# A change to a kernel

A Trainium2 kernel in raw Bass. Each change is traced through the code before it is run; then its result is given, and at the end why.

## The inputs

From the reference program:

~~~python
kernel_name = 'mk_perceiver_d2_seqx_r4_71cb23'
~~~

The reference program's inputs, by name, type and shape:

~~~text
x: float32 [2, 256, 256]
ctx_512: float32 [2, 4096, 128]
L0_xattn_Wq: float32 [256, 256]
L0_xattn_Wkv: float32 [512, 128]
L0_xattn_Wo: float32 [256, 256]
L0_attn_conv_w: float32 [256, 1, 4]
L0_attn_conv_b: float32 [256]
L0_attn_A: float32 [256, 16]
L0_attn_Bp_w: float32 [16, 256]
L0_attn_Bp_b: float32 [16]
L0_attn_Cp_w: float32 [16, 256]
L0_attn_Cp_b: float32 [16]
L0_attn_D: float32 [256]
L0_attn_gate_w: float32 [256, 256]
L0_attn_gate_b: float32 [256]
L0_attn_out_w: float32 [256, 256]
L0_attn_out_b: float32 [256]
L0_attn_ln_g: float32 [256]
L0_attn_ln_b: float32 [256]
L0_ffn_w_freq_real: float32 [256, 256]
L0_ffn_w_freq_imag: float32 [256, 256]
L0_ffn_bias: float32 [256]
L1_xattn_Wq: float32 [256, 256]
L1_xattn_bq: float32 [256]
L1_xattn_Wk: float32 [128, 256]
L1_xattn_bk: float32 [256]
L1_xattn_Wv: float32 [128, 256]
L1_xattn_bv: float32 [256]
L1_attn_wq: float32 [256, 256]
L1_attn_bq: float32 [256]
L1_attn_wk: float32 [256, 256]
L1_attn_bk: float32 [256]
L1_attn_wv: float32 [256, 256]
L1_attn_bv: float32 [256]
L1_attn_wo: float32 [256, 256]
L1_attn_bo: float32 [256]
L1_ffn_W1: float32 [8, 1024, 256]
L1_ffn_W2: float32 [8, 256, 1024]
L1_ffn_Wr: float32 [8, 256]
~~~

## The kernel

This version passes the check below. Parts that the changes do not touch are left out, as marked.

~~~python
from contextlib import ExitStack
import numpy as np
import concourse.bass as bass
from concourse import mybir
F32 = mybir.dt.float32
F32R = mybir.dt.float32r
U32 = mybir.dt.uint32
ALU = mybir.AluOpType
ACT = mybir.ActivationFunctionType
AX = mybir.AxisListType
P = 128
B, L, D = 2, 256, 256
T = B * L
NT = T // P
QT = L // P
KF = D // P
S, LAT = 4096, 128
H, DH = 16, 16
SCALE = DH ** -0.5
EPS = 1e-5
NST, TAPS = 16, 4
E, F = 8, 1024
# ... lines 23 to 25 left out
GH = 4
NG = B * H // GH
KT = S // P
CK = 1024
NC = S // CK
PK = 512
NPC = B * S // PK
RB = 3 * DH
RS = 2 * RB
VW = GH * (DH + 1)
# ... lines 36 to 43 stand in the diff
    ctx = ExitStack()
    with ctx:
        def sb(name, shape, dt=F32):
            return ctx.enter_context(nc.sbuf_tensor(name, shape, dt))
        def sem(name):
            return ctx.enter_context(nc.semaphore(name))
        ps = ctx.enter_context(nc.psum_tensor("ps", [P, 8, 512], F32))
        k_stack = sb("k_stack", [P, 2, 2, S], F32R)
        qm_stack = sb("qm_stack", [P, 2, 2, 2 * L], F32R)
        qe_stack = sb("qe_stack", [P, 2, 2, 2 * L], F32R)
        k_hi = sb("k_hi", [P, 2, 2, PK], F32R)
        k_lo = sb("k_lo", [P, 2, 2, PK], F32R)
# ... lines 56 to 61 left out
        q_hi = k_stack[:, 1, 0, 0:2 * T].rearrange("p (c t) -> p c t", c=2)
        q_lo = k_stack[:, 1, 0, 2 * T:4 * T].rearrange("p (c t) -> p c t", c=2)
# ... lines 64 to 66 left out
        xnT = sb("xnT", [P, KF, T])
# ... lines 68 to 70 left out
        rstd = sb("rstd", [P, NT])
# ... lines 72 to 92 stand in the diff
        OB, LG, LB, FB, BV1, BV5, BO5, BQ5R = range(len(ROWS))
# ... lines 94 to 106 left out
        o_raw = carve(NG + 1, L)
# ... lines 108 to 113 stand in the diff
        uf = carve(2, KF, D)
        assert off[0] <= 2 * KT * VW + PRING * 512 + (NG + 1) * L
        off[0] = 2 * KT * VW + PRING * 512 + (NG + 1) * L
# ... lines 117 to 163 left out
        oT5 = carve(KF, T)
# ... lines 165 to 186 left out
        iota5, iota6 = iota_t[:, :], iota_t[:, 0:E]
        umask3 = sb("umask3", [HU, H, TOPU])
        umask = sb("umask", [HU, 8])
# ... lines 190 to 197 stand in the diff
            if name not in sems:
                sems[name] = ctx.enter_context(nc.semaphore(name))
            return sems[name]
        block = ctx.enter_context(nc.Block())
        def f32(v):
            return v.bitcast(F32)
        def scaled_rows(v, n):
            return v.unsqueeze(1).to_broadcast([P, n, D])
        @block.sync
        def _(sp):
# ... lines 208 to 273 stand in the diff
                    sp.wait_ge(s("mx_ready"), (g + 1) * UNITS)
                    load_q(qm_stack, "qm_in", g + 2, par)
                    for c in range(NC):
                        sp.wait_ge(s("s_ready"), 2 * KT * g + 2 * (KT // NC) * (c + 1))
                        load_k(g + 2, par, c)
                    load_q(qe_stack, "qe_in", g + 2, par)
                    sp.wait_ge(s("pv_done"), KT * (g + 1) + 2)
                    load_v(g + 2, par)
            for b in range(B):
                if b == 0:
                    sp.wait_ge(s("y2_ready"), 1)
                else:
                    sp.wait_ge(s("oc_ready"), 1)
                sp.dma_start(ctxT, a["ctxT"][:, b * S:(b + 1) * S]).then_inc(s("c4_in"), 16)
                sp.dma_start(ctxN, a["ctx"][b].rearrange("(k p) l -> p k l", p=P)).then_inc(s("c4_in"), 16)
# ... lines 289 to 293 left out
            sp.wait_ge(s("a5_done"), 1)
            for e in range(2):
                load_expert(e, e)
            with sp.Fori(0, E // 2 - 1) as i:
                for par in range(2):
                    sp.wait_ge(s("y_ready"), NT * (2 * i + par + 1) + NT)
                    load_expert(2 * i + par + 2, par)
            sp.wait_ge(s("x_done"), 1)
            sp.dma_start(a["out"].rearrange("(j p) f -> p j f", p=P), X[:, :, :]).then_inc(s("out_done"), 16)
            sp.wait_ge(s("out_done"), 16)
        @block.gpsimd
        def _(pool):
            steps = [0]
            def step(ins):
                steps[0] += 1
                ins.then_inc(s("pool_step"), 1)
                pool.wait_ge(s("pool_step"), steps[0])
# ... lines 311 to 315 left out
            onezero(ident[:, :], [(ALU.is_equal, 0, [[-1, P]], 1)])
# ... lines 317 to 331 stand in the diff
            step(pool.memset(head_ones, 1.0))
            hv = head_ones.rearrange("p (g c) -> p g c", g=4)
            step(pool.affine_select(out=hv, in_=hv, compare_op=ALU.is_equal, fill=0.0, base=-DH,
# ... lines 335 to 346 left out
            onezero(bd5[:, :, :].rearrange("p c (h u) -> p c h u", u=TOPU),
                    [(ALU.is_ge, 0, [[P, KF], [-DH, H], [0, TOPU]], 1),
# ... lines 349 to 357 stand in the diff
                for c in range(KF):
# ... lines 359 to 368 left out
            for k in range(16):
# ... lines 370 to 374 left out
                pool.tensor_tensor(qm5[:, k % 4, :, :], q.unsqueeze(1).to_broadcast([P, 4, P]),
                                   head_mask[:, 4 * (hq % 2):4 * (hq % 2) + 4].unsqueeze(2).to_broadcast([P, 4, P]),
# ... lines 377 to 445 stand in the diff
                        act.wait_ge(s("s_ready"), 2 * KT * g + 2 * st + bk + 1)
                        act.wait_ge(s("pv_done"), KT * g + st + 1)
# ... lines 448 to 458 stand in the diff
                    exp_pass(2 * i + par, par)
            for par in range(2):
# ... lines 461 to 473 stand in the diff
            for c in range(KF):
                act.wait_ge(s("gate_mm"), c + 1)
                act.activation(gate[:, c, :], ps[:, c, :], ACT.Silu, bias=vecs[:, GB, c:c + 1]
                               ).then_inc(s("gate_ready"), 1)
            for n in range(NST):
# ... lines 479 to 481 left out
                act.activation(c_bc[:, n % 2, :], ps[:, 2 + n % 2, :], ACT.Copy).then_inc(s("c_bc_ready"), 1)
# ... lines 483 to 529 left out
        def _(pe):
            def mm(out, lhsT, rhs, start=True, stop=True):
                return pe.matmul(out, lhsT, rhs, start=start, stop=stop, skip_group_check=True)
            pe.sem_inc(s("pv_done"), 2)
            pe.sem_inc(s("y_ready"), NT)
            def transpose_xn(k):
                pe.wait_ge(s("ln_xn"), TURNS[k])
                for c in range(KF):
                    for j in range(NT):
                        ins = pe.transpose(ps[:, 6 + c, j * P:(j + 1) * P], xn[:, j, c * P:(c + 1) * P], ident[:, :])
# ... lines 540 to 553 stand in the diff
                    n = 0
                    for wi, ti in terms[r]:
                        for c in range(KF):
                            ins = mm(ps[:, r, m * D:(m + 1) * D], wf[:, wi, c, m * P:(m + 1) * P], dft[:, ti, c, :],
# ... lines 558 to 563 stand in the diff
                for r in range(2):
                    for c in range(KF):
                        ins = mm(ps[:, 2, m * D:(m + 1) * D], dft[:, 3 + r, c, m * P:(m + 1) * P], uf[:, r, c, :],
# ... lines 567 to 595 stand in the diff
                q0 = (j % 2) * L + qt * P
                for hf in range(2):
                    k0 = c * CK + hf * 512
                    ins = mm(ps[:, 2 * (un % 2) + hf, :], qm_stack[0:RS, par, j // 2, q0:q0 + P],
                             k_stack[0:RS, par, j // 2, k0:k0 + 512])
                ins.then_inc(s("mx_ready"), 1)
            def grp(g, par):
                if isinstance(g, int):
                    return g // 2 + 1
                return loads[0]
            loads = [None]
            def max_turn(g):
                pe.wait_ge(s("nm_ready"), g + 1)
                for c in range(8):
                    ins = mm(ps[0:1, c // 4, (c % 4) * P:(c % 4 + 1) * P], nm_t[:, c:c + 1], ident_r[:, :])
# ... lines 611 to 617 stand in the diff
                    for ab in range(2):
                        ins = mm(ps[:, 4 + bk, ab * L:(ab + 1) * L],
                                 k_stack[0:RS + 1, par, bk, st * P:(st + 1) * P],
                                 qe_stack[0:RS + 1, par, bk, ab * L:(ab + 1) * L])
                    ins.then_inc(s("s_ready"), 1)
            def values(g, par, st):
                if st == 0:
                    pe.wait_ge(s(f"vs_in{par}"), 16 * grp(g, par))
# ... lines 626 to 632 left out
            def units_at(st):
                lo = min(UNITS, (st * UNITS + 27) // 28)
                hi = min(UNITS, ((st + 1) * UNITS + 27) // 28)
                return range(lo, hi)
            def group_pass(g, par, following, load_now, load_next):
                for st in range(KT):
# ... lines 639 to 644 left out
                    if following:
                        loads[0] = load_next
                        for un in units_at(st):
                            max_unit(g + 1, 1 - par, un)
                            if un == UNITS - 1:
# ... lines 650 to 661 stand in the diff
                group_pass(2 * i, 0, True, i + 1, i + 1)
                group_pass(2 * i + 1, 1, True, i + 1, i + 2)
            group_pass(NG - 2, 0, True, NG // 2, NG // 2)
            group_pass(NG - 1, 1, False, NG // 2, NG // 2)
            pe.wait_ge(s("o_evac"), NG + 2)
            pe.wait_ge(s("masks_ready"), 1)
            for g in range(NG):
                if g >= 2:
                    pe.wait_ge(s("o_norm"), g - 1)
                mm(ps[:, g % 2, 0:L], head_ones, o_raw[:, g + 1, :]).then_inc(s("o_sums"), 1)
            pe.wait_ge(s("wo_in"), 16 * GH)
            for j in range(NT):
                b = j // QT
                pe.wait_ge(s("o_norm"), 4 * (b + 1))
                for g in range(4):
                    ins = mm(ps[:, 2 + j // 2, (j % 2) * D:(j % 2 + 1) * D], o_n[:, 4 * b + g, (j % 2) * P:(j % 2 + 1) * P],
# ... lines 678 to 684 stand in the diff
                ins.then_inc(s("gate_mm"), 1)
# ... lines 686 to 691 left out
            def add_states(n):
                for c in range(KF):
                    k = KF * n + c
                    pe.wait_ge(s("hc_ready"), k + 1)
                    mm(ps[:, 4 + c, :], ident[:, :], hc[:, k % 4, :], n == 0, n == NST - 1).then_inc(s("hc_used"), 1)
            for n in range(NST):
                if n >= 2:
                    pe.wait_ge(s("b_used"), n - 1)
                mm(ps[:, n % 2, :], sel_n[:, n:n + 1].to_broadcast([64, P]), bc_hl[:, :]).then_inc(s("b_ready"), 1)
# ... lines 701 to 714 left out
            for j in range(NT):
                for c in range(KF):
                    ins = mm(ps[:, j // 2, (j % 2) * D:(j % 2 + 1) * D], xnT[:, c, j * P:(j + 1) * P], m_dft[:, c, :],
# ... lines 718 to 724 stand in the diff
                ins.then_inc(s("q1_mm"), 1)
# ... lines 726 to 735 left out
            for b in range(B):
# ... lines 737 to 780 left out
                for qt in range(QT):
# ... lines 782 to 798 stand in the diff
            for k in range(16):
# ... lines 800 to 848 left out
                ins.then_inc(s("oT5_mm"), 1)
# ... lines 850 to 860 stand in the diff
            ins.then_inc(s("r_mm"), 1)
            pe.wait_ge(s("r_copied"), 1)
            with pe.Fori(0, E // 2) as i:
# ... lines 864 to 881 left out
        def _(dve):
            steps = [0]
            def step(ins):
# ... lines 885 to 891 stand in the diff
                return ps[:, bank:bank + 2, :].rearrange("p a (b d) -> p (a b) d", d=D)
            def layernorm(k, src, transposed=True):
# ... lines 894 to 909 left out
# ... lines 910 to 917 stand in the diff
                dve.tensor_tensor(q_lo[:, c, :], ps[:, 4 + c, :], f32(q_hi[:, c, :]), ALU.subtract
                                  ).then_inc(s("q_lo_ready"), 1)
            dve.wait_ge(s("m_mm"), 1)
# ... lines 921 to 938 stand in the diff
                    dve.wait_ge(s("mx_ready"), UNITS * g + un + 1)
                    dve.tensor_reduce(mxp[:, 2 * j + qt, c:c + 1],
                                      ps[:, 2 * (un % 2):2 * (un % 2) + 2, :].rearrange("p a b -> p (a b)"),
                                      AX.X, ALU.max).then_inc(s("mx_used"), 1)
                dve.wait_ge(s("mx_used"), UNITS * (g + 1) + 2)
                dve.tensor_reduce(nm_t[:, :], mxp, AX.X, ALU.max, negate=True).then_inc(s("nm_ready"), 1)
# ... lines 945 to 951 stand in the diff
            max_pass(NG - 1, 1)
            for g in range(NG):
# ... lines 954 to 960 left out
            for c in range(KF):
                step(dve.memset(xpad[:, c, :, 0:TAPS - 1], 0.0))
            dve.wait_ge(s("ln_tr"), 2)
# ... lines 964 to 971 stand in the diff
                step(dve.tensor_scalar(cv, xpad[:, c, :, 0:L], conv_w[:, c, 0:1], vecs[:, CB, c:c + 1],
                                       ALU.mult, ALU.add))
                for t in range(1, TAPS):
# ... lines 975 to 1008 left out
            for c in range(KF):
                step(dve.scalar_tensor_tensor(yT[:, c, :], u[:, c, :], vecs[:, DD, c:c + 1], ps[:, 4 + c, :],
# ... lines 1011 to 1017 stand in the diff
            layernorm(2, xn, transposed=False)
            step(dve.tensor_tensor(xn[:, :, :], xn[:, :, :], scaled_rows(rows[:, LG, :], NT), ALU.mult))
            step(dve.tensor_tensor(X[:, :, :], X[:, :, :], scaled_rows(rows[:, LB, :], NT), ALU.add))
# ... lines 1021 to 1036 left out
            for b in range(B):
# ... lines 1038 to 1047 left out
                dve.tensor_tensor(nm4f.unsqueeze(2), qb, mx4[:, :, 5:6], ALU.subtract).then_inc(s("nm4_cols"), 1)
# ... lines 1049 to 1123 left out
            dve.sem_inc(s("a5_done"), 1)
# ... lines 1125 to 1127 left out
            dve.tensor_copy(r6.rearrange("p a b -> p (a b)"), ps[:, 4, 0:NT * E]).then_inc(s("r_copied"), 1)
            dve.wait_ge(s("r_copied"), 1)
            step(dve.tensor_reduce(c6[:, :, 0:1], r6, AX.X, ALU.max))
            dve.tensor_tensor(r6, r6, c6[:, :, 0:1].to_broadcast([P, NT, E]), ALU.subtract).then_inc(s("r_ready"), 1)
# ... lines 1132 to 1159 left out
            dve.wait_ge(s("y_used"), NT * E + NT)
            dve.sem_inc(s("x_done"), 1)
_LAYOUT = {
    "x": ("x", lambda v: v.reshape(T, D)),
    "ctx": ("ctx_512", lambda v: v),
    "ctxT": ("ctx_512", lambda v: v.transpose(2, 0, 1).reshape(LAT, B * S)),
# ... lines 1166 to 1191 stand in the diff
    w = 2 * np.pi * ((k[:, None] * k[None, :]) % D) / D
    c, sn = np.cos(w), np.sin(w)
    return np.stack([c, sn, -sn, c / D, sn / D]).astype(np.float32)
def kernel(**inputs):
# ... lines 1196 to 1198 left out
    arrays, a = {}, {}
    for name, (source, layout) in _LAYOUT.items():
        arrays[f"in_{name}"] = np.ascontiguousarray(layout(np.asarray(inputs[source])))
# ... lines 1202 to 1207 stand in the diff
    a["out"] = nc.dram_tensor("out", (T, D), F32, kind="ExternalOutput").ap()
# ... lines 1209 to 1211 left out
~~~

## The check

Each version is built for the chip and then run in the instruction-level simulator with its race detector on. The run must end, and the outputs must be finite and agree with the reference within bounds. A version can fail by a data race, a semaphore race, a deadlock, NaN or inf, wrong values, a read of memory that it has not written, or a refusal by the build. The simulator fills memory that was never written with NaN and refuses most reads of bytes that still belong to an earlier tile.

## Change 1, to the kernel above

~~~diff
--- before.py
+++ after.py
@@ -36,8 +36,13 @@
 UNITS = 32
 PRING = 4
 TURNS = {0: 1, 1: 2, 3: 3, 4: 4, 5: 5, 6: 6}
-CRED = 16 * 12
+CRED = 16 * 3
+LOADQ, LOADK = 16 * 6, 16 * 3
 VECS = ("L0_attn_conv_b", "L0_attn_D", "L0_attn_gate_b", "L1_xattn_bq", "L1_xattn_bk", "L1_attn_bq", "L1_attn_bk")
+PACK = (("L0_attn_gate_w", D), ("L0_attn_out_w", D), ("L0_attn_Bp_w", NST), ("L0_attn_Cp_w", NST), ("L0_attn_Bp_w", NST),
+        ("L0_attn_Cp_w", NST), ("L1_xattn_Wq", D), ("L1_xattn_Wk", LAT), ("L1_attn_wq", D), ("L1_attn_wk", D),
+        ("L1_attn_wv", D), ("L1_attn_wo", D), ("L1_ffn_Wr", E), ("L0_attn_conv_w", TAPS), ("L0_attn_A", NST))
+AS_IS = ("L1_xattn_Wq", "L0_attn_conv_w", "L0_attn_A")
 ROWS = ("L0_attn_out_b", "L0_attn_ln_g", "L0_attn_ln_b", "L0_ffn_bias", "L1_xattn_bv", "L1_attn_bv", "L1_attn_bo",
         "L1_attn_bq")
 def perceiver(nc, a):
@@ -72,21 +77,22 @@
         w_a = sb("w_a", [P, KF, D])
         w_kv = sb("w_kv", [P, 2 * D])
         w_o = sb("w_o", [P, NG // B, D])
-        w_gate = sb("w_gate", [P, KF, D])
-        w_out = sb("w_out", [P, KF, D])
-        bc_w = sb("bc_w", [P, KF, 64])
+        w_all = sb("w_all", [P, KF, sum(n for _, n in PACK)])
+        col = [0]
+        def packed(*names):
+            n = sum(w for _, w in names)
+            v = w_all[:, :, col[0]:col[0] + n]
+            col[0] += n
+            return v
+        w_gate, w_out, bc_w, w_q1, w_k1 = (packed(*PACK[i:j]) for i, j in ((0, 1), (1, 2), (2, 6), (6, 7), (7, 8)))
+        w5 = [packed(PACK[i]) for i in range(8, 12)]
+        w_r, conv_w, a_log = (packed(PACK[i]) for i in range(12, 15))
         bc_b = sb("bc_b", [64, 1])
-        conv_w = sb("conv_w", [P, KF, TAPS])
         vecs = sb("vecs", [P, len(VECS), KF])
-        a_log = sb("a_log", [P, KF, NST])
         a_dec = sb("a_dec", [P, KF, NST])
         rows = sb("rows", [P, len(ROWS), D])
         m_dft = sb("m_dft", [P, KF, D])
-        w_q1 = sb("w_q1", [P, KF, D])
-        w_k1 = sb("w_k1", [P, KF, LAT])
         w_v1 = sb("w_v1", [P, D])
-        w5 = sb("w5", [P, 4, KF, D])
-        w_r = sb("w_r", [P, KF, E])
         head_mask = sb("head_mask", [P, 8])
         arena = sb("arena", [P, 13568])
         CB, DD, GB, BQ1, BK1, BQ5, BK5 = range(len(VECS))
@@ -108,6 +114,7 @@
         cx = carve(2, PK)
         v_stage = carve(2, NG // B, PK // P, VW)
         mxp = carve(8, NC)
+        k_full = o_raw[:, 0:NG, :].rearrange("p g l -> p (g l)").rearrange("p (r k f) -> p r k f", r=2, k=2)
         off[0] = 0
         dft = carve(5, KF, D)
         wf = carve(2, KF, D)
@@ -190,8 +197,8 @@
         sel_e = sb("sel_e", [2 * H, B, HU])
         bd5 = sb("bd5", [P, KF, HU])
         bdT5 = sb("bdT5", [HU, D])
-        qd = nc.dram_tensor("q_parts", [NG, 2, GH * DH, L], F32, kind="Internal").ap()
-        kd = nc.dram_tensor("k_parts", [NG, 2, GH * DH, S], F32, kind="Internal").ap()
+        qd = nc.dram_tensor("q_parts", [2, NG, GH * DH, L], F32, kind="Internal").ap()
+        kd = nc.dram_tensor("k_parts", [2, NG, GH * DH, S], F32, kind="Internal").ap()
         vd = nc.dram_tensor("v_parts", [NG, P, KT, VW], F32, kind="Internal").ap()
         sems = {}
         def s(name):
@@ -208,66 +215,77 @@
             for par in range(2):
                 sp.sem_inc(s(f"st_out{par}"), CRED)
             sp.dma_start(X[:, :, :], a["x"].rearrange("(j p) f -> p j f", p=P)).then_inc(s("x_in"), 16)
-            sp.dma_start(w_kv[:, :], a["wkvT"]).then_inc(s("w0_in"), 16)
+            sp.dma_start(w_kv[:, :], a["wkvT"]).then_inc(s("wkv_in"), 16)
             sp.dma_start(w_a[:, :, :], a["wqT"].rearrange("(c p) n -> p c n", p=P)).then_inc(s("w0_in"), 16)
             for n in range(2):
                 sp.dma_start(cx[:, n, :], a["ctxT"][:, n * PK:(n + 1) * PK]).then_inc(s(f"cx_in{n}"), 16)
-            sp.wait_ge(s("q_hi_ready"), KF)
-            sp.wait_ge(s("q_lo_ready"), KF)
-            for g in range(NG):
-                b, c, r = g // 4, (g % 4) // 2, 64 * (g % 2)
-                for i, part in enumerate((q_hi, q_lo)):
-                    sp.dma_start(qd[g, i], f32(part[r:r + 64, c, b * L:(b + 1) * L])).then_inc(s("q_out"), 16)
             def load_ctx(n, par):
                 sp.dma_start(cx[:, par, :], a["ctxT"][:, bass.ds(n * PK, PK)]).then_inc(s(f"cx_in{par}"), 16)
             def store_parts(b, nb, n, par):
-                sp.wait_ge(s("kl_done"), 2 * n + 2 + 4)
-                sp.wait_ge(s("v_done"), 2 * n + 2 + 4)
-                for g in range(4):
-                    for i, part in enumerate((k_hi, k_lo)):
-                        sp.dma_start(kd[b * 4 + g, i, :, bass.ds(nb * PK, PK)],
-                                     f32(part[64 * (g % 2):64 * (g % 2) + 64, par, g // 2, :])
-                                     ).then_inc(s(f"st_out{par}"), 16)
-                for g in range(4):
-                    sp.dma_start(vd[b * 4 + g, :, bass.ds(nb * 4, 4), :],
-                                 v_stage[:, par, g, :, :]).then_inc(s(f"st_out{par}"), 16)
-            for b in range(B):
-                with sp.Fori(0, 4 if b == 0 else 3) as i:
-                    for par in range(2):
-                        n = (i + 4 * b) * 2 + par
-                        sp.wait_ge(s("kv_ready"), 4 * n + 4)
-                        load_ctx(n + 2, par)
-                        store_parts(b, i * 2 + par, n, par)
-            for par in range(2):
-                store_parts(1, 6 + par, NPC - 2 + par, par)
+                sp.wait_ge(s("kl_done"), 2 * n + 2)
+                sp.wait_ge(s("v_done"), 2 * n + 2 + 2)
+                for i, part in enumerate((k_hi, k_lo)):
+                    sp.dma_start(kd[i, 4 * b:4 * b + 4, :, bass.ds(nb * PK, PK)].rearrange(
+                        "(c g) r k -> (g r) c k", g=2), f32(part[:, par, :, :])).then_inc(s(f"st_out{par}"), 16)
+                sp.dma_start(vd[4 * b:4 * b + 4, :, bass.ds(nb * 4, 4), :].rearrange("g p k v -> p g k v"),
+                             v_stage[:, par, :, :, :]).then_inc(s(f"st_out{par}"), 16)
             def load_q(buf, name, g, par):
                 for ab in range(2):
                     for blk, hl in enumerate((0, 0, 1)):
-                        r = ab * RB + blk * DH
-                        src = qd[bass.ds(g, 1), hl].rearrange("g (r a d) q -> d (g r) a q", a=2, d=DH)[:, :, ab, :]
+                        r = blk * 2 * DH + ab * DH
+                        src = qd[hl, bass.ds(g, 1)].rearrange("g (r a d) q -> d (g r) a q", a=2, d=DH)[:, :, ab, :]
                         sp.dma_start(f32(buf[r:r + DH, par, :, ab * L:(ab + 1) * L]), src).then_inc(s(f"{name}{par}"), 16)
             def load_k(g, par, c):
-                for ab in range(2):
-                    for blk, hl in enumerate((0, 1, 0)):
-                        r = ab * RB + blk * DH
-                        src = kd[bass.ds(g, 1), hl, :, c * CK:(c + 1) * CK].rearrange(
-                            "g (r a d) k -> d (g r) a k", a=2, d=DH)[:, :, ab, :]
-                        sp.dma_start(f32(k_stack[r:r + DH, par, :, c * CK:(c + 1) * CK]), src
-                                     ).then_inc(s(f"ks_in{par}{c}"), 16)
+                for blk, hl in enumerate((0, 1, 0)):
+                    src = kd[hl, bass.ds(g, 1), :, c * CK:(c + 1) * CK].rearrange("g (r d) k -> d (g r) k", d=2 * DH)
+                    sp.dma_start(f32(k_stack[blk * 2 * DH:(blk + 1) * 2 * DH, par, :, c * CK:(c + 1) * CK]), src
+                                 ).then_inc(s(f"ks_in{par}{c}"), 16)
             def load_v(g, par):
                 sp.dma_start(v_grp[:, par, :, :], vd[bass.ds(g, 1)].rearrange("g p k v -> p (g k) v")
                              ).then_inc(s(f"vs_in{par}"), 16)
-            sp.wait_ge(s("q_out"), 16 * 2 * NG)
+            def chunk_traffic(b, nb, par, last=False):
+                n = b * NPC // B + nb
+                if not last:
+                    sp.wait_ge(s("kv_ready"), 4 * n + 4)
+                    load_ctx(n + 2, par)
+                store_parts(b, nb, n, par)
+            for i in range(NC):
+                for par in range(2):
+                    chunk_traffic(0, 2 * i + par, par)
+                if i >= 1:
+                    for par in range(2):
+                        sp.wait_ge(s(f"st_out{par}"), 16 * 3 * i + CRED)
+                    load_k(0, 0, i - 1)
+            sp.wait_ge(s("q_hi_ready"), KF)
+            sp.wait_ge(s("q_lo_ready"), KF)
+            for i, part in enumerate((q_hi, q_lo)):
+                for b in range(B):
+                    sp.dma_start(qd[i, 4 * b:4 * b + 4].rearrange("(c g) r q -> (g r) c q", g=2),
+                                 f32(part[:, :, b * L:(b + 1) * L])).then_inc(s("q_out"), 16)
             for par in range(2):
-                sp.wait_ge(s(f"st_out{par}"), 16 * 12 * NPC // 2 + CRED)
+                sp.wait_ge(s(f"st_out{par}"), 16 * 3 * NC + CRED)
+            load_k(0, 0, NC - 1)
+            sp.wait_ge(s("q_out"), 16 * 2 * B)
             sp.wait_ge(s("q_zero"), 2)
+            load_q(qm_stack, "qm_in", 0, 0)
             sp.wait_ge(s("dft_done"), 1)
-            for g in range(2):
-                load_q(qm_stack, "qm_in", g, g)
-                for c in range(NC):
-                    load_k(g, g, c)
-                load_q(qe_stack, "qe_in", g, g)
-                load_v(g, g)
+            for i in range(NC):
+                for par in range(2):
+                    chunk_traffic(1, 2 * i + par, par, last=i == NC - 1)
+                if i == 0:
+                    load_q(qe_stack, "qe_in", 0, 0)
+                    load_v(0, 0)
+                elif i == 1:
+                    load_q(qm_stack, "qm_in", 1, 1)
+                    load_k(1, 1, 0)
+                elif i == 2:
+                    for c in range(1, NC):
+                        load_k(1, 1, c)
+                else:
+                    load_q(qe_stack, "qe_in", 1, 1)
+                    load_v(1, 1)
+            for par in range(2):
+                sp.wait_ge(s(f"st_out{par}"), 16 * 3 * NPC // 2 + CRED)
             with sp.Fori(0, NG // 2 - 1) as i:
                 for par in range(2):
                     g = i * 2 + par
@@ -317,15 +335,15 @@
             step(pool.memset(f32(ident_r[:, :]), 1.0))
             step(pool.affine_select(out=ident_r[:, :], in_=f32(ident_r[:, :]), compare_op=ALU.is_equal, fill=0.0,
                                     base=0, pattern=[[-1, P]], channel_multiplier=1))
-            pool.memset(f32(qm_stack[:, :, :, :]), 0.0).then_inc(s("q_zero"), 1)
-            pool.wait_ge(s("q_zero"), 1)
-            pool.memset(f32(qe_stack[:, :, :, :]), 0.0).then_inc(s("q_zero"), 1)
-            pool.wait_ge(s("q_zero"), 2)
-            step(pool.memset(v_stage, 1.0))
-            pool.memset(f32(k_stack[RS:RS + 1, 0, :, :]), 1.0).then_inc(s("ones_rows"), 1)
-            pool.wait_ge(s("ones_rows"), 1)
-            step(pool.memset(w_o[:, :, :], 0.0))
-            pool.sem_inc(s("pool_ready"), 1)
+            with pool.Fori(0, NPC // 2) as i:
+                for par in range(2):
+                    n = 2 * i + par
+                    for k in range(2):
+                        pool.wait_ge(s("k_copied"), 2 * n + k + 3)
+                        pool.wait_ge(s(f"st_out{par}"), CRED * (i + 1))
+                        pool.tensor_tensor(k_lo[:, par, k, :], k_full[:, par, k, :], f32(k_hi[:, par, k, :]),
+                                           ALU.subtract).then_inc(s("kl_done"), 1)
+            pool.wait_ge(s("wo_zero"), 1)
             for j in range(GH):
                 pool.dma_start(w_o[32 * j:32 * j + DH, :, :],
                                a["woT"].rearrange("(g j d) o -> j d g o", j=GH, d=DH)[j]).then_inc(s("wo_in"), 16)
@@ -349,9 +367,6 @@
                      (ALU.is_ge, DH - 1, [[-P, KF], [DH, H], [0, TOPU]], -1)])
             onezero(bdT5[:, :].rearrange("p (h d) -> p h d", d=DH),
                     [(ALU.is_ge, 0, [[-TOPU, H], [0, DH]], 1), (ALU.is_ge, TOPU - 1, [[TOPU, H], [0, DH]], -1)])
-            pool.wait_ge(s("q_out"), 16 * 2 * NG)
-            pool.memset(f32(k_stack[RS:RS + 1, 1, :, :]), 1.0).then_inc(s("ones_rows"), 1)
-            pool.wait_ge(s("ones_rows"), 2)
             pool.sem_inc(s("masks_ready"), 1)
             k = 0
             for n in range(NST):
@@ -377,69 +392,52 @@
                                    ALU.mult).then_inc(s("qm5_ready"), 1)
         @block.scalar
         def _(act):
-            act.sem_inc(s("v_done"), 4)
+            act.sem_inc(s("v_done"), 2)
+            act.sem_inc(s("k_copied"), 2)
             act.sem_inc(s("p_ready"), 2)
             act.sem_inc(s("o_evac"), 1)
             act.sem_inc(s("hs_ready"), 4)
+            act.dma_start(wf[:, :, :, :], a["freqT"].rearrange("m (c p) n -> p m c n", p=P)).then_inc(s("dft_in"), 16)
             act.dma_start(dft[:, :, :, :], a["dft"].rearrange("m (c p) n -> p m c n", p=P)).then_inc(s("dft_in"), 16)
-            act.dma_start(wf[:, 0, :, :], a["frT"].rearrange("(c p) n -> p c n", p=P)).then_inc(s("dft_in"), 16)
-            act.dma_start(wf[:, 1, :, :], a["fiT"].rearrange("(c p) n -> p c n", p=P)).then_inc(s("dft_in"), 16)
+            act.dma_start(w_all[:, :, :], a["packed"].rearrange("(c p) n -> p c n", p=P)).then_inc(s("w_in"), 16)
+            act.dma_start(w_v1[:, :], a["wv1"]).then_inc(s("w_in"), 16)
+            act.dma_start(bc_b[:, :], a["bc_b"]).then_inc(s("w_in"), 16)
+            act.dma_start(vecs[:, :, :], a["vecs"]).then_inc(s("w_in"), 16)
+            act.dma_start(rows[:, :, :], a["rows"].unsqueeze(0).to_broadcast([P, len(ROWS), D])
+                          ).then_inc(s("w_in"), 16)
             def std(k):
                 act.wait_ge(s("ln_var"), k + 1)
                 act.activation(sd[:, :], mv[:, :, 1], ACT.Sqrt).then_inc(s("ln_sd"), 1)
             def xnT_0(k):
                 act.wait_ge(s("ln_tr"), TURNS[k])
                 act.activation(xnT[:, 0, :], ps[:, 6, :], ACT.Copy).then_inc(s("lnT_a"), 1)
+            def project_out(lo, hi):
+                with act.Fori(lo, hi) as i:
+                    for par in range(2):
+                        n = 2 * i + par
+                        act.wait_ge(s(f"st_out{par}"), CRED * (i + 1))
+                        for k in range(2):
+                            act.wait_ge(s("kv_ready"), 4 * n + k + 1)
+                            act.activation(k_hi[:, par, k, :], ps[:, 4 + k, :], ACT.Copy)
+                            act.activation(k_full[:, par, k, :], ps[:, 4 + k, :], ACT.Copy).then_inc(s("k_copied"), 1)
+                        for k in range(2):
+                            act.wait_ge(s("kv_ready"), 4 * n + k + 3)
+                            for kk in range(2):
+                                dst = v_stage[:, par, :, 2 * k + kk, :].rearrange("p g (j v) -> p g j v", v=DH + 1)
+                                src = ps[:, 6 + k, kk * D:(kk + 1) * D].rearrange("p (g j v) -> p g j v", g=4, j=GH)
+                                ins = act.activation(dst[:, :, :, 0:DH], src, ACT.Copy)
+                            ins.then_inc(s("v_done"), 1)
+            act.wait_ge(s("v_ones"), 1)
+            project_out(0, NPC // 4)
+            act.wait_ge(s("uf_ready"), 1)
+            act.activation(uf[:, :, :, :].rearrange("p a b c -> p (a b c)"),
+                           ps[:, 0:2, :].rearrange("p a b -> p (a b)"), ACT.Copy).then_inc(s("uf_done"), 1)
             std(0)
             xnT_0(0)
-            for name, dst, src in (
-                    ("w2_in", w_gate[:, :, :], a["gateT"].rearrange("(c p) n -> p c n", p=P)),
-                    ("w2_in", w_out[:, :, :], a["outT"].rearrange("(c p) n -> p c n", p=P)),
-                    ("w2_in", bc_w[:, :, 0:16], a["bpT"].rearrange("(c p) n -> p c n", p=P)),
-                    ("w2_in", bc_w[:, :, 16:32], a["cpT"].rearrange("(c p) n -> p c n", p=P)),
-                    ("w2_in", bc_w[:, :, 32:48], a["bpT"].rearrange("(c p) n -> p c n", p=P)),
-                    ("w2_in", bc_w[:, :, 48:64], a["cpT"].rearrange("(c p) n -> p c n", p=P)),
-                    ("w2_in", bc_b[0:16, :], a["bpb"].rearrange("(n o) -> n o", o=1)),
-                    ("w2_in", bc_b[16:32, :], a["cpb"].rearrange("(n o) -> n o", o=1)),
-                    ("w2_in", bc_b[32:48, :], a["bpb"].rearrange("(n o) -> n o", o=1)),
-                    ("w2_in", bc_b[48:64, :], a["cpb"].rearrange("(n o) -> n o", o=1)),
-                    ("w2_in", conv_w[:, :, :], a["conv_w"].rearrange("(c p) k -> p c k", p=P)),
-                    ("w2_in", a_log[:, :, :], a["a_log"].rearrange("(c p) n -> p c n", p=P)),
-                    ("w4_in", w_q1[:, :, :], a["wq1"].rearrange("(c p) n -> p c n", p=P)),
-                    ("w4_in", w_k1[:, :, :], a["wk1T"].rearrange("(c p) n -> p c n", p=P)),
-                    ("w4_in", w_v1[:, :], a["wv1"]),
-                    ("w5_in", w5[:, 0, :, :], a["wq5T"].rearrange("(c p) n -> p c n", p=P)),
-                    ("w5_in", w5[:, 1, :, :], a["wk5T"].rearrange("(c p) n -> p c n", p=P)),
-                    ("w5_in", w5[:, 2, :, :], a["wv5T"].rearrange("(c p) n -> p c n", p=P)),
-                    ("w5_in", w5[:, 3, :, :], a["wo5T"].rearrange("(c p) n -> p c n", p=P)),
-                    ("w6_in", w_r[:, :, :], a["wrT"].rearrange("(c p) n -> p c n", p=P))):
-                act.dma_start(dst, src).then_inc(s(name), 16)
-            act.dma_start(vecs[:, :, :], a["vecs"]).then_inc(s("vec_in"), 16)
-            act.dma_start(rows[:, :, :], a["rows"].unsqueeze(0).to_broadcast([P, len(ROWS), D])
-                          ).then_inc(s("row_in"), 16)
             for c in range(KF):
                 act.wait_ge(s("q_ready"), c + 1)
                 act.activation(q_hi[:, c, :], ps[:, 4 + c, :], ACT.Copy).then_inc(s("q_hi_ready"), 1)
-            act.wait_ge(s("uf_ready"), 1)
-            act.activation(uf[:, :, :, :].rearrange("p a b c -> p (a b c)"),
-                           ps[:, 0:2, :].rearrange("p a b -> p (a b)"), ACT.Copy).then_inc(s("uf_done"), 1)
-            with act.Fori(0, NPC // 2) as i:
-                for par in range(2):
-                    n = 2 * i + par
-                    for k in range(2):
-                        act.wait_ge(s("kv_ready"), 4 * n + k + 1)
-                        act.wait_ge(s(f"st_out{par}"), CRED * (i + 1))
-                        act.activation(k_hi[:, par, k, :], ps[:, 4 * par + k, :], ACT.Copy).then_inc(s("kh_done"), 1)
-                    for k in range(2):
-                        act.wait_ge(s("kv_ready"), 4 * n + k + 3)
-                        if k == 0 and par == 0:
-                            act.wait_ge(s("pool_ready"), 1)
-                        for kk in range(2):
-                            dst = v_stage[:, par, :, 2 * k + kk, :].rearrange("p g (j v) -> p g j v", v=DH + 1)
-                            src = ps[:, 4 * par + 2 + k, kk * D:(kk + 1) * D].rearrange(
-                                "p (g j v) -> p g j v", g=4, j=GH)
-                            ins = act.activation(dst[:, :, :, 0:DH], src, ACT.Copy)
-                        ins.then_inc(s("v_done"), 1)
+            project_out(NPC // 4, NPC // 2)
             def exp_pass(g, par):
                 for st in range(KT):
                     for bk in range(2):
@@ -448,11 +446,10 @@
                         act.activation(probs[:, (2 * st + bk) % PRING, :], ps[:, 4 + bk, :], ACT.Exp,
                                        scale=SCALE).then_inc(s("p_ready"), 1)
                     if st == 2:
-                        if isinstance(g, int) or par == 0:
-                            pass
                         act.wait_ge(s("pv_done"), KT * g + 2)
                         act.activation(o_raw[:, bass.ds(g, 1), :], ps[:, 7 - par, 0:L].unsqueeze(1),
                                        ACT.Copy).then_inc(s("o_evac"), 1)
+            act.wait_ge(s("kl_done"), 2 * NPC)
             act.wait_ge(s("pv_zero"), 1)
             with act.Fori(0, NG // 2 - 1) as i:
                 for par in range(2):
@@ -461,13 +458,12 @@
                 exp_pass(NG - 2 + par, par)
             act.wait_ge(s("pv_done"), KT * NG + 2)
             act.activation(o_raw[:, NG, :], ps[:, 7, 0:L], ACT.Copy).then_inc(s("o_evac"), 1)
-            act.wait_ge(s("w2_in"), 16 * 12)
+            act.wait_ge(s("w_in"), 16 * 5)
             act.activation(a_dec[:, :, :], a_log[:, :, :], ACT.Exp).then_inc(s("act_step"), 1)
             act.wait_ge(s("act_step"), 1)
             act.activation(a_dec[:, :, :], a_dec[:, :, :], ACT.Exp, scale=-1.0).then_inc(s("a_dec_ready"), 1)
             std(1)
             xnT_0(1)
-            act.wait_ge(s("vec_in"), 16)
             for c in range(KF):
                 act.wait_ge(s("conv_ready"), c + 1)
                 act.activation(u[:, c, :], conv[:, c, :], ACT.Silu).then_inc(s("u_ready"), 1)
@@ -540,14 +536,23 @@
                 ins.then_inc(s("ln_tr"), 1)
                 pe.wait_ge(s("lnT_a"), TURNS[k])
                 pe.wait_ge(s("lnT_d"), TURNS[k])
-            pe.wait_ge(s("pool_step"), 2)
-            transpose_xn(0)
-            pe.wait_ge(s("w0_in"), 32)
-            for m in range(KF):
-                for c in range(KF):
-                    ins = mm(ps[:, 4 + m, :], w_a[:, c, m * P:(m + 1) * P], xnT[:, c, :], c == 0, c == KF - 1)
-                ins.then_inc(s("q_ready"), 1)
-            pe.wait_ge(s("dft_in"), 48)
+            def project(par, i):
+                n = 2 * i + par
+                pe.wait_ge(s(f"cx_in{par}"), 16 * (i + 1))
+                for m in range(2):
+                    pe.wait_ge(s("k_copied"), 2 * n + m + 1)
+                    mm(ps[:, 4 + m, :], w_kv[:, m * P:(m + 1) * P], cx[:, par, :]).then_inc(s("kv_ready"), 1)
+                for m in range(2):
+                    pe.wait_ge(s("v_done"), 2 * n + m + 1)
+                    for kk in range(2):
+                        t = 2 * m + kk
+                        ins = mm(ps[:, 6 + m, kk * D:(kk + 1) * D], cx[:, par, t * P:(t + 1) * P], w_kv[:, D:2 * D])
+                    ins.then_inc(s("kv_ready"), 1)
+            pe.wait_ge(s("wkv_in"), 16)
+            with pe.Fori(0, NPC // 4) as i:
+                for par in range(2):
+                    project(par, i)
+            pe.wait_ge(s("dft_in"), 32)
             terms = (((0, 0), (1, 2)), ((0, 1), (1, 0)))
             for r in range(2):
                 for m in range(KF):
@@ -558,6 +563,15 @@
                                      n == 0, n == 3)
                             n += 1
             ins.then_inc(s("uf_ready"), 1)
+            pe.wait_ge(s("pool_step"), 2)
+            pe.wait_ge(s("v_done"), NPC + 2)
+            pe.wait_ge(s("k_copied"), NPC + 2)
+            transpose_xn(0)
+            pe.wait_ge(s("w0_in"), 16)
+            for m in range(KF):
+                for c in range(KF):
+                    ins = mm(ps[:, 4 + m, :], w_a[:, c, m * P:(m + 1) * P], xnT[:, c, :], c == 0, c == KF - 1)
+                ins.then_inc(s("q_ready"), 1)
             pe.wait_ge(s("uf_done"), 1)
             for m in range(KF):
                 n = 0
@@ -567,29 +581,14 @@
                                  n == 0, n == 3)
                         n += 1
             ins.then_inc(s("m_mm"), 1)
-            pe.wait_ge(s("m_ready"), 1)
             pe.wait_ge(s("q_hi_ready"), KF)
             pe.wait_ge(s("q_lo_ready"), KF)
-            with pe.Fori(0, NPC // 2) as i:
-                for par in range(2):
-                    n = 2 * i + par
-                    pe.wait_ge(s(f"cx_in{par}"), 16 * (i + 1))
-                    for m in range(2):
-                        pe.wait_ge(s("kl_done"), 2 * n + m + 1)
-                        mm(ps[:, 4 * par + m, :], w_kv[:, m * P:(m + 1) * P], cx[:, par, :]).then_inc(s("kv_ready"), 1)
-                    for m in range(2):
-                        pe.wait_ge(s("v_done"), 2 * n + m + 1)
-                        for kk in range(2):
-                            t = 2 * m + kk
-                            ins = mm(ps[:, 4 * par + 2 + m, kk * D:(kk + 1) * D], cx[:, par, t * P:(t + 1) * P],
-                                     w_kv[:, D:2 * D])
-                        ins.then_inc(s("kv_ready"), 1)
             def max_unit(g, par, un):
                 c, j, qt = un // 8, (un % 8) // 2, un % 2
                 if un == 0:
-                    pe.wait_ge(s(f"qm_in{par}"), 96 * grp(g, par))
+                    pe.wait_ge(s(f"qm_in{par}"), LOADQ * grp(g, par))
                 if un % 8 == 0:
-                    pe.wait_ge(s(f"ks_in{par}{c}"), 96 * grp(g, par))
+                    pe.wait_ge(s(f"ks_in{par}{c}"), LOADK * grp(g, par))
                 if un == 0 and not (isinstance(g, int) and g == 0):
                     pe.wait_ge(s("nm_row"), g)
                 pe.wait_ge(s("mx_used"), UNITS * g + un + 1)
@@ -611,7 +610,7 @@
                 ins.then_inc(s("nmt_ready"), 1)
             def scores(g, par, st):
                 if st == 0:
-                    pe.wait_ge(s(f"qe_in{par}"), 96 * grp(g, par))
+                    pe.wait_ge(s(f"qe_in{par}"), LOADQ * grp(g, par))
                     pe.wait_ge(s("nm_row"), g + 1)
                 for bk in range(2):
                     pe.wait_ge(s("p_ready"), 2 * KT * g + 2 * st + bk + 1)
@@ -650,12 +649,16 @@
                                 max_turn(g + 1)
                     loads[0] = load_now
                     values(g, par, st)
-            pe.wait_ge(s("kl_done"), 2 * NPC + 4)
-            pe.wait_ge(s("v_done"), 2 * NPC + 4)
+            for n in range(NPC // 2):
+                project(n % 2, (NPC // 2 + n) // 2)
+                if n == 0:
+                    pe.wait_ge(s("m_ready"), 1)
+                for un in range(n * UNITS // (NPC // 2), (n + 1) * UNITS // (NPC // 2)):
+                    max_unit(0, 0, un)
+            pe.wait_ge(s("k_copied"), 2 * NPC + 2)
+            pe.wait_ge(s("v_done"), 2 * NPC + 2)
             pe.wait_ge(s("pv_zero"), 1)
             pe.wait_ge(s("ones_rows"), 2)
-            for un in range(UNITS):
-                max_unit(0, 0, un)
             max_turn(0)
             scores(0, 0, 0)
             with pe.Fori(0, NG // 2 - 1) as i:
@@ -678,7 +681,7 @@
                              w_o[:, g, :], g == 0, g == 3)
             ins.then_inc(s("y1_ready"), 1)
             transpose_xn(1)
-            pe.wait_ge(s("w2_in"), 16 * 12)
+            pe.wait_ge(s("w_in"), 16 * 5)
             for m in range(KF):
                 for c in range(KF):
                     ins = mm(ps[:, m, :], w_gate[:, c, m * P:(m + 1) * P], xnT[:, c, :], c == 0, c == KF - 1)
@@ -718,7 +721,6 @@
                              c == 0, c == KF - 1)
             ins.then_inc(s("y3_ready"), 1)
             transpose_xn(4)
-            pe.wait_ge(s("w4_in"), 48)
             for m in range(KF):
                 for c in range(KF):
                     ins = mm(ps[:, m, :], w_q1[:, c, m * P:(m + 1) * P], xnT[:, c, :], c == 0, c == KF - 1)
@@ -782,17 +784,16 @@
                     ins = mm(ps[:, 2, qt * D:(qt + 1) * D], ocT[:, qt * P:(qt + 1) * P], w_v1[:, :])
                 ins.then_inc(s("y4_ready"), 1)
             transpose_xn(5)
-            pe.wait_ge(s("w5_in"), 64)
             for w in range(2):
                 for m in range(KF):
                     for c in range(KF):
-                        ins = mm(ps[:, 2 * w + m, :], w5[:, w, c, m * P:(m + 1) * P], xnT[:, c, :], c == 0, c == KF - 1)
+                        ins = mm(ps[:, 2 * w + m, :], w5[w][:, c, m * P:(m + 1) * P], xnT[:, c, :], c == 0, c == KF - 1)
                     ins.then_inc(s("qk5_mm"), 1)
             for w in range(2):
                 for j in range(NT):
                     for c in range(KF):
                         ins = mm(ps[:, 4 + 2 * w + j // 2, (j % 2) * D:(j % 2 + 1) * D], xnT[:, c, j * P:(j + 1) * P],
-                                 w5[:, 2 * w, c, :], c == 0, c == KF - 1)
+                                 w5[2 * w][:, c, :], c == 0, c == KF - 1)
                 ins.then_inc(s("qv5_mm"), 1)
             pe.wait_ge(s("k5_ready"), 1)
             pe.wait_ge(s("qv5_ready"), 2)
@@ -850,11 +851,10 @@
             pe.wait_ge(s("oT5_ready"), 1)
             for j in range(NT):
                 for c in range(KF):
-                    ins = mm(ps[:, 2 + j // 2, (j % 2) * D:(j % 2 + 1) * D], oT5[:, c, j * P:(j + 1) * P], w5[:, 3, c, :],
+                    ins = mm(ps[:, 2 + j // 2, (j % 2) * D:(j % 2 + 1) * D], oT5[:, c, j * P:(j + 1) * P], w5[3][:, c, :],
                              c == 0, c == KF - 1)
             ins.then_inc(s("y5_ready"), 1)
             transpose_xn(6)
-            pe.wait_ge(s("w6_in"), 16)
             for j in range(NT):
                 for c in range(KF):
                     ins = mm(ps[:, 4, E * j:E * (j + 1)], xnT[:, c, j * P:(j + 1) * P], w_r[:, c, :], c == 0, c == KF - 1)
@@ -885,7 +885,6 @@
                 steps[0] += 1
                 ins.then_inc(s("dve_step"), 1)
                 dve.wait_ge(s("dve_step"), steps[0])
-            dve.sem_inc(s("kl_done"), 4)
             dve.sem_inc(s("mx_used"), 2)
             dve.sem_inc(s("y_used"), NT)
             def tiles(bank):
@@ -910,8 +909,13 @@
             def xnT_1(k):
                 dve.wait_ge(s("ln_tr"), TURNS[k])
                 dve.tensor_copy(xnT[:, 1, :], ps[:, 7, :]).then_inc(s("lnT_d"), 1)
+            dve.memset(v_stage, 1.0).then_inc(s("v_ones"), 1)
             dve.wait_ge(s("x_in"), 16)
             layernorm(0, X)
+            dve.memset(f32(qm_stack[:, :, :, :]), 0.0).then_inc(s("q_zero"), 1)
+            dve.memset(f32(qe_stack[:, :, :, :]), 0.0).then_inc(s("q_zero"), 1)
+            dve.memset(f32(k_stack[RS:RS + 1, 0, :, :]), 1.0).then_inc(s("ones_rows"), 1)
+            dve.memset(w_o[:, :, :], 0.0).then_inc(s("wo_zero"), 1)
             xnT_1(0)
             for c in range(KF):
                 dve.wait_ge(s("q_hi_ready"), c + 1)
@@ -921,18 +925,6 @@
             dve.tensor_copy(m_dft[:, :, :].rearrange("p a b -> p (a b)"), ps[:, 2, :]).then_inc(s("m_ready"), 1)
             dve.wait_ge(s("m_ready"), 1)
             dve.sem_inc(s("dft_done"), 1)
-            with dve.Fori(0, NPC // 2) as i:
-                for par in range(2):
-                    n = 2 * i + par
-                    for k in range(2):
-                        dve.wait_ge(s("kh_done"), 2 * n + k + 1)
-                        dve.wait_ge(s(f"st_out{par}"), CRED * (i + 1))
-                        dve.tensor_tensor(k_lo[:, par, k, :], ps[:, 4 * par + k, :], f32(k_hi[:, par, k, :]),
-                                          ALU.subtract).then_inc(s("kl_done"), 1)
-            dve.wait_ge(s("kv_ready"), 4 * NPC)
-            dve.wait_ge(s("v_done"), 2 * NPC + 4)
-            dve.wait_ge(s("kl_done"), 2 * NPC + 4)
-            dve.memset(ps[:, 6:8, 0:L], 0.0).then_inc(s("pv_zero"), 1)
             def max_pass(g, par):
                 for un in range(UNITS):
                     c, j, qt = un // 8, (un % 8) // 2, un % 2
@@ -945,7 +937,11 @@
                 dve.wait_ge(s("nmt_ready"), g + 1)
                 dve.tensor_copy(qe_stack[RS:RS + 1, par, :, :], ps[0:1, 0:2, :]).then_inc(s("nm_row"), 1)
             dve.wait_ge(s("q_zero"), 2)
+            dve.wait_ge(s("q_out"), 16 * 2 * B)
+            dve.memset(f32(k_stack[RS:RS + 1, 1, :, :]), 1.0).then_inc(s("ones_rows"), 1)
             max_pass(0, 0)
+            dve.wait_ge(s("v_done"), 2 * NPC + 2)
+            dve.memset(ps[:, 6:8, 0:L], 0.0).then_inc(s("pv_zero"), 1)
             with dve.Fori(0, NG // 2 - 1) as i:
                 for par in range(2):
                     max_pass(2 * i + par + 1, 1 - par)
@@ -964,8 +960,7 @@
             xnT_1(1)
             dve.wait_ge(s("lnT_d"), 2)
             dve.wait_ge(s("lnT_a"), 2)
-            dve.wait_ge(s("w2_in"), 16 * 12)
-            dve.wait_ge(s("vec_in"), 16)
+            dve.wait_ge(s("w_in"), 16 * 5)
             for c in range(KF):
                 step(dve.tensor_copy(xpad[:, c, :, TAPS - 1:], xnT[:, c, :].rearrange("p (b l) -> p b l", b=B)))
                 cv = conv[:, c, :].rearrange("p (b l) -> p b l", b=B)
@@ -1011,7 +1006,6 @@
                                               ALU.mult, ALU.add))
                 ins = dve.tensor_tensor(yT[:, c, :], yT[:, c, :], gate[:, c, :], ALU.mult)
             ins.then_inc(s("yT_ready"), 1)
-            dve.wait_ge(s("row_in"), 16)
             step(dve.tensor_tensor(xn[:, :, :], xn[:, :, :], scaled_rows(rows[:, OB, :], NT), ALU.add))
             dve.wait_ge(s("y2_ready"), 1)
             step(dve.tensor_tensor(xn[:, :, :], xn[:, :, :], tiles(6), ALU.add))
@@ -1166,26 +1160,9 @@
     "wqT": ("L0_xattn_Wq", lambda v: v.T),
     "wkvT": ("L0_xattn_Wkv", lambda v: v.T),
     "woT": ("L0_xattn_Wo", lambda v: v.T),
-    "conv_w": ("L0_attn_conv_w", lambda v: v.reshape(D, TAPS)),
-    "a_log": ("L0_attn_A", lambda v: v),
-    "bpT": ("L0_attn_Bp_w", lambda v: v.T),
-    "bpb": ("L0_attn_Bp_b", lambda v: v),
-    "cpT": ("L0_attn_Cp_w", lambda v: v.T),
-    "cpb": ("L0_attn_Cp_b", lambda v: v),
-    "gateT": ("L0_attn_gate_w", lambda v: v.T),
-    "outT": ("L0_attn_out_w", lambda v: v.T),
-    "frT": ("L0_ffn_w_freq_real", lambda v: v.T),
-    "fiT": ("L0_ffn_w_freq_imag", lambda v: v.T),
-    "wq1": ("L1_xattn_Wq", lambda v: v),
-    "wk1T": ("L1_xattn_Wk", lambda v: v.T),
     "wv1": ("L1_xattn_Wv", lambda v: v),
-    "wq5T": ("L1_attn_wq", lambda v: v.T),
-    "wk5T": ("L1_attn_wk", lambda v: v.T),
-    "wv5T": ("L1_attn_wv", lambda v: v.T),
-    "wo5T": ("L1_attn_wo", lambda v: v.T),
     "w1T": ("L1_ffn_W1", lambda v: v.transpose(0, 2, 1)),
     "w2T": ("L1_ffn_W2", lambda v: v.transpose(0, 2, 1)),
-    "wrT": ("L1_ffn_Wr", lambda v: v.T),
 }
 def dft_tables():
     k = np.arange(D)
@@ -1202,6 +1179,12 @@
     arrays["in_vecs"] = np.ascontiguousarray(
         np.stack([np.asarray(inputs[n]).reshape(KF, P).T for n in VECS], axis=1))
     arrays["in_rows"] = np.stack([np.asarray(inputs[n]) for n in ROWS])
+    arrays["in_packed"] = np.concatenate(
+        [v.reshape(D, n) if name in AS_IS else v.T for name, n, v in
+         ((name, n, np.asarray(inputs[name])) for name, n in PACK)], axis=1)
+    arrays["in_bc_b"] = np.concatenate([np.asarray(inputs["L0_attn_Bp_b"]), np.asarray(inputs["L0_attn_Cp_b"])] * 2
+                                       ).reshape(4 * NST, 1)
+    arrays["in_freqT"] = np.stack([np.asarray(inputs["L0_ffn_w_freq_real"]).T, np.asarray(inputs["L0_ffn_w_freq_imag"]).T])
     arrays["in_dft"] = dft_tables()
     for name, v in arrays.items():
         a[name[3:]] = nc.dram_tensor(name, v.shape, mybir.dt.from_np(v.dtype), kind="ExternalInput").ap()
~~~

### Trace

1. Hunks in order.
- Constants: CRED becomes 48, LOADQ 96, LOADK 48; PACK and AS_IS list the packed weights.
- SBUF: one `w_all` replaces `w_gate`, `w_out`, `bc_w`, `w_q1`, `w_k1`, `w5`, `w_r`, `conv_w`, `a_log`. `k_full` views `o_raw[:, 0:NG, :]`.
- DRAM: `qd` and `kd` become part-major.
- SP: three stores per chunk, `chunk_traffic`, and loads of groups 0 and 1 woven between chunks.
- Pool: the memsets go, and a `k_lo` loop over 16 chunks arrives. The par-1 ones row goes.
- ACT: fewer weight DMAs on `w_in`, and `project_out` in two halves with `k_copied`.
- PE: `project` on banks 4-7. The first eight chunks come before the Fourier work, and the last eight are interleaved with `max_unit(0, 0, un)`.
- DVE: takes the memsets and loses the `k_lo` loop; the `pv_zero` memset moves below `max_pass(0, 0)`.
- Host: `in_packed`, `in_bc_b`, `in_freqT`.

2. Space and packing. PACK widths are 256+256+64+256+128+1024+8+4+16 = 2012 columns per `KF`, the sum of the tensors replaced, so SBUF does not grow. `PACK[2:6]` is Bp, Cp, Bp, Cp, as the four old `bc_w` loads were. `w5[w]` slices follow wq, wk, wv, wo. AS_IS holds the three that were not transposed. Nothing wrong here.

3. Does `k_full` overlay anything live? It is 8·256 = 2048 words = 2·2·512. The offset assignment puts the end of `o_raw` at 4352+2048+2304 = 8704, so it starts at 6400 if `v_grp` and `probs` come first, as that sum implies. The `dft`, `wf`, `uf` overlay ends at 2560+1024+1024 = 4608, below that. ACT writes `o_raw[g]` only in `exp_pass`, after `act.wait_ge(s("kl_done"), 2 * NPC)`, which is 32; Pool makes 2 increments for each of 16 chunks. Closed by that wait.

4. Chunk credits. `k_copied` and `v_done` start at 2.
- Chunk 0: PE waits for 1 and 2. Chunk 1: PE waits for 3 and 4, which are ACT's reads of banks 4 and 5 for chunk 0.
- Pool waits for `2 * n + k + 3`, which is 3 for the first copy. The `k_hi` write precedes the counted `k_full` write on ScalarE, whose queue the Trainium skill calls strict FIFO, so the increment covers both.
- Reuse of `k_hi`, `k_lo`, `k_full` and `v_stage` waits for `st_out{par}` at 48·(i+1). Trip 0 passes on credit; trip 1 needs 96, all three stores of the previous chunk of that parity; trip 7 needs 384.
- Middle: after eight chunks both counters are 18, which matches `NPC + 2`. The last values are 34 = `2 * NPC + 2`.

5. Can the wait before `load_k(0, 0, 0)` be met by the wrong DMA? At i = 1, chunk 2's stores are issued before SP waits for `st_out0` ≥ 96. Those stores first need `kl_done` ≥ 6, which follows ACT and Pool having seen 96 from chunk 0 alone. The later increments therefore cannot stand in for chunk 0's.

6. Layout. Stores use `"(c g) r k -> (g r) c k"` with g = 2, so partition 64g+r and block c hold group 2c+g, as before. K rows become blk·32 + a·16 + d; `load_q` uses `blk * 2 * DH + ab * DH`, the same order. Rows end at 96 = RS, so the ones row at 96 stays separate. `load_k` makes 3 DMAs, 48; `load_q` 6, 96. These agree with LOADK and LOADQ.

7. Moved memsets. `v_ones` precedes ACT's first `v_stage` write. `q_zero` reaches 2 before SP loads `qm_stack`. The par-1 ones row overlies `q_hi` and `q_lo`, and DVE waits for `q_out` at 16·2·2 = 64, the four stores. `wo_zero` precedes the `w_o` DMAs. `pool_ready` loses its increment together with its printed wait. `ident_r` reaches PE in order through `kl_done`, the stores, `st_out`, and ACT's increments.

8. First half on PE. The eight projections need `cx`, `w_kv`, ACT, Pool and SP, none of which waits on later PE work at that point. The Fourier product then fills banks 0-1, ACT drains it, `transpose_xn(0)` uses 6-7 after `v_done` 18, and q uses 4-5. The waits on `q_hi_ready` and `q_lo_ready` free banks 4-5 before chunk 8. Progress is possible.

9. Second half. `project(n % 2, (8 + n) // 2)` gives chunk 8 for n = 0 and chunk 15 for n = 7, with four units after each. `m_ready` frees bank 2 before unit 0. DVE's `max_pass(0, 0)` consumes the units through `mx_used`, so all 32 units run. PE then reaches, in this order: `k_copied` 34, `v_done` 34, `pe.wait_ge(s("pv_zero"), 1)`, `pe.wait_ge(s("ones_rows"), 2)`, `max_turn(0)`.

10. Who raises `pv_zero`, and when? The only printed increment is `dve.memset(ps[:, 6:8, 0:L], 0.0).then_inc(s("pv_zero"), 1)`, now placed after `max_pass(0, 0)` and a `v_done` wait. Does `max_pass(0, 0)` return without PE's help? Its body, after the unit loop, reduces into `nm_t` with `nm_ready`, then runs `dve.wait_ge(s("nmt_ready"), g + 1)` and the copy into `qe_stack[RS:RS + 1, par, :, :]`. Both lines carry the indentation of the function body, and lines 939-951 leave none out between. With g = 0 DVE needs `nmt_ready` ≥ 1.

11. Who raises `nmt_ready`? `ins.then_inc(s("nmt_ready"), 1)` at the end of `max_turn`. The first call is `max_turn(0)`, which stands after PE's `pv_zero` wait; the others are in `group_pass`, later still. No initial credit for it is printed among the `sem_inc` lines of ACT, PE or DVE. So DVE stops at `nmt_ready` 0 of 1, before its `pv_zero` memset, and PE stops at `pv_zero` 0 of 1, before the matmuls that raise `nmt_ready`. In the version before, the memset preceded `max_pass(0, 0)`, which broke no such ring; the move creates one.

12. Does another engine release it? ACT finishes `project_out` and waits for `pv_zero` too. SP stops in its `Fori` once it needs `s_ready`, which PE has not raised. Pool cannot increment either semaphore in the printed lines.

13. Weighing. The stores, credits, layout and overlays close. The ring between PE (`pv_zero`) and DVE (`nmt_ready`) holds on every schedule, because both orders are program order on one engine. No earlier fault was found in the printed lines, so the forecast is a hang just before `max_turn(0)`.

Verdict before the run: it deadlocks (chance of passing: 3 in 100).

### Result

The version deadlocked.

~~~text
DeadlockException: Deadlock detected!
simulate(): machine quiescent with 7 timeline(s) still parked — deadlock:
  Core 0: DVE waits for PE, PE waits for DVE.
  The program has branches, so an instruction said to be still to come may never run.
  Core 0: DVE is stuck at I-5874 (TensorCopy, kernel.py:938): nmt_ready (Sem198) is 0 and must be >= 1. PE I-2645 (Matmult, kernel.py:528) would add 1, but comes 8 instructions after I-2637, where PE is stuck; 3 more instructions would add to it.
  Core 0: PE is stuck at I-2637 (EventSemaphore, just before kernel.py:528): pv_zero (Sem169) is 0 and must be >= 1. DVE I-5876 (Memset, kernel.py:944) would add 1, but comes 1 instruction after I-5874, where DVE is stuck.
  Core 0: ACT is stuck at I-897 (RegisterMove): pv_zero (Sem169) is 0 and must be >= 1. DVE I-5876 (Memset, kernel.py:944) would add 1, but comes 1 instruction after I-5874, where DVE is stuck.
  Core 0: PL is stuck at I-592 (EventSemaphore, just before kernel.py:378): c_bc_ready (Sem148) is 0 and must be >= 1. ACT I-2110 (Activation, kernel.py:478) would add 1, but comes 662 instructions after I-897, where ACT is stuck; 15 more instructions would add to it.
  Core 0: SP is stuck at I-7003 (FusedRegOps, just before kernel.py:241): s_ready (Sem130) is 0 and must be >= 16. PE I-2650 (Matmult, kernel.py:528) would add 1, but comes 11 instructions after I-2637, where PE is stuck; 255 more instructions would add to it.
~~~

## Trying a fix

Step 11 found this fault: DVE I-5874 waits for `nmt_ready` (0 of 1), PE I-2637 for `pv_zero` (0 of 1). The repair lets PE run `max_turn(0)` first. Moving the memset before `max_pass(0, 0)` would instead block the interleaved units.

~~~diff
--- before.py
+++ after.py
@@ -658,7 +658,7 @@
             pe.wait_ge(s("k_copied"), 2 * NPC + 2)
             pe.wait_ge(s("v_done"), 2 * NPC + 2)
-            pe.wait_ge(s("pv_zero"), 1)
             pe.wait_ge(s("ones_rows"), 2)
             max_turn(0)
+            pe.wait_ge(s("pv_zero"), 1)
             scores(0, 0, 0)
             with pe.Fori(0, NG // 2 - 1) as i:
~~~

`max_turn(0)` needs `nm_ready`, which DVE raises before its `nmt_ready` wait, and writes only banks 0 and 1. DVE can then copy the row, clear banks 6 and 7, and raise `pv_zero`. PE still waits for that before scores and values. `v_done` reaches 34 independently. No count or space changes. The remaining risk is a second fault in later or left-out lines that the hang hid. Chance of passing: 86 in 100.

The patched version passed the check.

The run confirms that the swap cures the ring; the patched version was not run on a chip. It adds no order beyond the change's own and gives up no interleaving of projections with units. In the forecast, "independently" is too strong: chunk 15's projection follows 28 units that need DVE's `mx_used`, so `v_done` 34 is independent of `pv_zero` and `nmt_ready`, but not of DVE. DVE's clearing of banks 6 and 7 could also stand between `nm_ready` and the `nmt_ready` wait for g = 0.

## Why change 1 failed

The deciding rule is in the code: each engine's block runs in program order, and here each wait precedes the other engine's increment. Before the change, the `pv_zero` memset stood ahead of `max_pass(0, 0)`, which protected these lines.

A chip would hang too (not run): the Trainium skill's page "Debugging Trainium Hangs" counts an unsatisfiable set of semaphore waits among the usual causes.

The trace in hindsight. Steps 10 and 11 decided it and hold. The result also bears out step 12's standing of ACT and SP. Recounts agree: 2012 packed columns, `o_raw` at 6400 to 8704, counters 18 after eight chunks and 34 at the end, chunks 8 to 15 with four units each. Step 3's placement of `o_raw` was an inference from the offset sum, since some arena lines are left out. That the patched version passes agrees with the credits, layout and overlays of steps 3 to 9 in the simulator.

To carry over. When an instruction that raises a semaphore is moved later on its engine, list the waits that now stand before it, those inside calls included, and check whether meeting any of them needs the moved increment first, directly or through other engines.
